# Start-up of batch 0 reordered: interleaved even/odd projections, later value projections, low-part subtractions on GpSimd, separate rotation buffers

A Trainium2 kernel in raw Bass, reviewed for correctness before it was run.

## The reference

~~~python
import numpy as np
import jax
import jax.numpy as jnp
def _softmax(x, axis=-1):
    return jax.nn.softmax(x, axis=axis)
def _gelu(x):
    return jax.nn.gelu(x, approximate=True)
def _silu(x):
    return jax.nn.silu(x)
def _sigmoid(x):
    return jax.nn.sigmoid(x)
def _layernorm(x, axis=-1, eps=1e-05):
    m = jnp.mean(x, axis=axis, keepdims=True)
    v = jnp.var(x, axis=axis, keepdims=True)
    return (x - m) / jnp.sqrt(v + eps)
def _scatter_add(tgt, idx, src, axis=0):
    return tgt.at[idx].add(src)
def _segment_sum(src, seg, n):
    return jax.ops.segment_sum(src, seg, n)
kernel_name = 'mk_seq_postln_d1_jaxref_r4_2717a1'
def setup_inputs(seed: int=0):
    np.random.seed(seed)
    _w = jnp.asarray
    def _L0_attn_setup():
        import jax, jax.numpy as jnp
        import numpy as np
        HIDDEN = 256
        HEADS = 16
        HEAD_DIM = HIDDEN // HEADS
        ROPE_BASE = 10000.0
        def _rope_cos_sin(seq_len, dim):
            inv_freq = 1.0 / ROPE_BASE ** (jnp.arange(0, dim, 2, dtype=jnp.float32) / dim)
            t = jnp.arange(seq_len, dtype=jnp.float32)
            freqs = jnp.einsum('i,j->ij', t, inv_freq)
            emb = jnp.concatenate([freqs, freqs], axis=-1)
            return (jnp.cos(emb), jnp.sin(emb))
        def _apply_rope(x, cos, sin):
            x1, x2 = (x[..., 0::2], x[..., 1::2])
            c = cos[..., :x1.shape[-1]]
            s = sin[..., :x1.shape[-1]]
            return jnp.concatenate([x1 * c - x2 * s, x1 * s + x2 * c], axis=-1)
        key = jax.random.key(seed)
        ks = jax.random.split(key, 9)
        B, S = (4, 512)
        lim = 1.0 / np.sqrt(HIDDEN)
        def lin(kw, kb):
            W = jax.random.uniform(kw, (HIDDEN, HIDDEN), jnp.float32, -lim, lim)
            b = jax.random.uniform(kb, (HIDDEN,), jnp.float32, -lim, lim)
            return (W, b)
        Wq, bq = lin(ks[0], ks[1])
        Wk, bk = lin(ks[2], ks[3])
        Wv, bv = lin(ks[4], ks[5])
        Wo, bo = lin(ks[6], ks[7])
        x = jax.random.normal(ks[8], (B, S, HIDDEN), jnp.float32)
        return {'x': x, 'Wq': Wq, 'bq': bq, 'Wk': Wk, 'bk': bk, 'Wv': Wv, 'bv': bv, 'Wo': Wo, 'bo': bo}
    _L0_attn_in = _L0_attn_setup()
    def _L0_ffn_setup():
        import jax, jax.numpy as jnp
        import numpy as np
        EPS = 1e-05
        def _quantize(W):
            gamma = jnp.mean(jnp.abs(W))
            return jnp.clip(jnp.round(W / (gamma + EPS)), -1.0, 1.0)
        key = jax.random.key(seed)
        k_x, k_w1, k_b1, k_w2, k_b2 = jax.random.split(key, 5)
        n_embd = 256
        d_ff = 4 * n_embd
        B, S = (4, 1024)
        bound1 = 1.0 / np.sqrt(n_embd)
        bound2 = 1.0 / np.sqrt(d_ff)
        x = jax.random.normal(k_x, (B, S, n_embd), dtype=jnp.float32)
        W1 = jax.random.uniform(k_w1, (d_ff, n_embd), jnp.float32, -bound1, bound1)
        b1 = jax.random.uniform(k_b1, (d_ff,), jnp.float32, -bound1, bound1)
        W2 = jax.random.uniform(k_w2, (n_embd, d_ff), jnp.float32, -bound2, bound2)
        b2 = jax.random.uniform(k_b2, (n_embd,), jnp.float32, -bound2, bound2)
        return {'x': x, 'W1': W1, 'b1': b1, 'W2': W2, 'b2': b2}
    _L0_ffn_in = _L0_ffn_setup()
    _d = {'L0_attn_x': _L0_attn_in['x'], 'L0_attn_Wq': _L0_attn_in['Wq'], 'L0_attn_bq': _L0_attn_in['bq'], 'L0_attn_Wk': _L0_attn_in['Wk'], 'L0_attn_bk': _L0_attn_in['bk'], 'L0_attn_Wv': _L0_attn_in['Wv'], 'L0_attn_bv': _L0_attn_in['bv'], 'L0_attn_Wo': _L0_attn_in['Wo'], 'L0_attn_bo': _L0_attn_in['bo'], 'L0_ffn_W1': _L0_ffn_in['W1'], 'L0_ffn_b1': _L0_ffn_in['b1'], 'L0_ffn_W2': _L0_ffn_in['W2'], 'L0_ffn_b2': _L0_ffn_in['b2']}
    _x0 = _d['L0_attn_x']
    _d['L0_attn_x'] = jax.random.normal(jax.random.fold_in(jax.random.key(seed), 1), (16, 1024, 256), dtype=_x0.dtype)
    del _x0
    return _d
def reference(L0_attn_x, L0_attn_Wq, L0_attn_bq, L0_attn_Wk, L0_attn_bk, L0_attn_Wv, L0_attn_bv, L0_attn_Wo, L0_attn_bo, L0_ffn_W1, L0_ffn_b1, L0_ffn_W2, L0_ffn_b2):
    def _L0_attn_ref(x, Wq, bq, Wk, bk, Wv, bv, Wo, bo):
        import jax, jax.numpy as jnp
        import numpy as np
        HIDDEN = 256
        HEADS = 16
        HEAD_DIM = HIDDEN // HEADS
        ROPE_BASE = 10000.0
        def _rope_cos_sin(seq_len, dim):
            inv_freq = 1.0 / ROPE_BASE ** (jnp.arange(0, dim, 2, dtype=jnp.float32) / dim)
            t = jnp.arange(seq_len, dtype=jnp.float32)
            freqs = jnp.einsum('i,j->ij', t, inv_freq)
            emb = jnp.concatenate([freqs, freqs], axis=-1)
            return (jnp.cos(emb), jnp.sin(emb))
        def _apply_rope(x, cos, sin):
            x1, x2 = (x[..., 0::2], x[..., 1::2])
            c = cos[..., :x1.shape[-1]]
            s = sin[..., :x1.shape[-1]]
            return jnp.concatenate([x1 * c - x2 * s, x1 * s + x2 * c], axis=-1)
        B, S, _ = x.shape
        scale = HEAD_DIM ** (-0.5)
        def proj(W, b):
            y = jnp.einsum('bsd,ed->bse', x, W) + b
            return y.reshape(B, S, HEADS, HEAD_DIM).transpose(0, 2, 1, 3)
        q = proj(Wq, bq)
        k = proj(Wk, bk)
        v = proj(Wv, bv)
        cos, sin = _rope_cos_sin(S, HEAD_DIM)
        cos = cos[None, None]
        sin = sin[None, None]
        q = _apply_rope(q, cos, sin) * scale
        k = _apply_rope(k, cos, sin)
        attn = jnp.einsum('bhsd,bhtd->bhst', q, k)
        attn = jax.nn.softmax(attn, axis=-1)
        out = jnp.einsum('bhst,bhtd->bhsd', attn, v)
        out = out.transpose(0, 2, 1, 3).reshape(B, S, HIDDEN)
        return jnp.einsum('bsd,ed->bse', out, Wo) + bo
    def _L0_ffn_ref(x, W1, b1, W2, b2):
        import jax, jax.numpy as jnp
        import numpy as np
        EPS = 1e-05
        def _quantize(W):
            gamma = jnp.mean(jnp.abs(W))
            return jnp.clip(jnp.round(W / (gamma + EPS)), -1.0, 1.0)
        Wq1 = _quantize(W1)
        Wq2 = _quantize(W2)
        h = jax.nn.relu(jnp.einsum('bsd,fd->bsf', x, Wq1) + b1)
        out = jnp.einsum('bsf,df->bsd', h, Wq2) + b2
        return out
    x = L0_attn_x
    x = _layernorm(x + _L0_attn_ref(x, L0_attn_Wq, L0_attn_bq, L0_attn_Wk, L0_attn_bk, L0_attn_Wv, L0_attn_bv, L0_attn_Wo, L0_attn_bo), axis=-1)
    x = _layernorm(x + _L0_ffn_ref(x, L0_ffn_W1, L0_ffn_b1, L0_ffn_W2, L0_ffn_b2), axis=-1)
    return x
_drawn_inputs = setup_inputs
def setup_inputs(seed=0):
    import zlib
    import numpy as np
    out = dict(_drawn_inputs(seed))
    spreads = {}
    factors = {'L0_attn_Wq': 8.0,
     'L0_attn_bq': 8.0,
     'L0_attn_Wk': 8.0,
     'L0_attn_bk': 8.0,
     'L0_attn_Wv': 4.871,
     'L0_ffn_b1': 21.642,
     'L0_ffn_b2': 64.0,
     'L0_attn_bv': 4.683,
     'L0_attn_bo': 2.807}
    for name, (base, spread) in spreads.items():
        noise = np.random.default_rng([zlib.crc32(name.encode()), seed]).standard_normal(out[name].shape)
        drawn = base * np.exp(spread * noise) if base else spread * noise
        out[name] = jnp.asarray(drawn.astype(out[name].dtype))
    for name, factor in factors.items():
        out[name] = (out[name] * factor).astype(out[name].dtype)
    return out
~~~

## The kernel before

This version passed the check below.

Parts that the change does not touch are left out, as marked.

~~~python
import numpy as np
import concourse.bass as bass
from concourse import mybir
from contextlib import ExitStack
B, S, D = 16, 1024, 256
H, HD = 16, 16
F = 1024
P = 128
G = 4
HG = H // G
TQ = S // G
TL = TQ // P
TT = S // P
KC = D // P
FT = F // P
QH = 2
NQ = S // QH
STEPS = QH * TT
VW = HD + 1
PARTS = 2
TERMS = 3
ROWS = TERMS * HD
MROWS = 2
UPPER = P // 2
RING = 3
SC_BANKS = 2
MS_BANKS = 3
HALF = HG // 2
Q_PARTS = [0, 0, 1]
K_PARTS = [0, 1, 0]
EPS = 1e-5
Q_SCALE = HD ** -0.5
NS1 = HG * TT * 2
OWN_STEPS = 4
HALF_TILES = NS1 // QH
IN_WAIT = 12
TERNARY_PIECES = 4
JOBS_BEHIND = ("e0", "o0", "v0", "t3a", "f0", "f2", "g0", "g2")
PROJ_JOBS = {1: [{2: "e0", 3: "e1", 4: "o0", 5: "o1", 6: "v0", 7: "v1"}],
             2: [{0: "e0", 1: "e1", 2: "o0", 3: "o1", 4: "v0", 5: "v1"}, {8: "e0", 9: "e1", 10: "o0", 11: "o1", 12: "v0", 13: "v1"}]}
TAIL_JOBS = {0: "t3a", 1: "t3b", 6: "t4", 8: "f0", 9: "f1", 10: "f2", 11: "f3", 12: "g0", 13: "g1", 14: "g2", 15: "g3"}
SPLIT_STEP = 14
SECOND_SPLIT_STEP = 5
RECIP_AT = (10, 3)
FIRST_NORM = {(1, 1): "sum 0", (1, 2): "sum 1", (1, 3): "stats 0", (3, 2): "stats 1", (3, 3): "moments 0"}
SECOND_SUMS = {(15, 1): "sum 0", (15, 2): "sum 1"}
LAST_PERIOD = 11
LAST_JOBS = {0: "t3a", 1: "t3b", 6: "t4", 7: "f0", 8: "f1", 9: "f2", 10: "f3", 13: "g0", 14: "g1", 15: "g2", 16: "g3"}
LAST_FIRST_NORM = {(1, 1): "sum 0", (1, 2): "sum 1", (2, 1): "stats 0", (2, 3): "stats 1", (3, 0): "moments 0"}
LAST_SECOND_NORM = {(16, 1): "sum 0", (16, 2): "sum 1", (17, 1): "stats 0", (17, 3): "stats 1", (18, 0): "moments 0"}
LAST_RECIP_AT = (3, 3)
LAST_LOW_AT = (6, 2)
SECOND_NORM = {(0, 1): "stats 0", (0, 3): "stats 1", (2, 0): "moments 0"}
MAXIMA_AT = {(OWN_STEPS, 0): "combine 1", (OWN_STEPS, 1): "turn 1",
# ... lines 55 to 92 left out
    own = 4 * OWN_STEPS
    for n in range(own):
        tiles = []
        for i in [begin + n] + ([begin + own + n % 4] if n % 4 == n // 4 else []):
            tiles.append((0, 0, at, i))
            at += 1
        parts.append(tiles)
    return parts
FIRST_TILES = in_first_unit()
FIRST_ORDER = [*range(0, HALF_TILES, 2), *range(1, HALF_TILES, 2)]
def maxima_of(b, g, part):
    if part is None:
        return None
    kind, qh = part.split()[0], int(part.split()[1])
    ahead = 1 - qh
    return kind, b + (g + ahead) // G, (g + ahead) % G, qh
def tile_of(n):
    k, upper = n // 4, n % 4 < 2
    return HALF * upper + k // (TT // 2) % HALF, k // TT * (TT // 2) + k % (TT // 2), n % 2
# ... lines 112 to 118 left out
def build(nc, x, xt, wqk, bqk, wv, bvc, wo, bo, w1, b1, w2, b2, rope, ident, out):
# ... lines 120 to 122 left out
    ALU = mybir.AluOpType
    ACT = mybir.ActivationFunctionType
    AX = mybir.AxisListType
    qk_d = nc.dram_tensor("qk_parts", (B, 2, D, PARTS, S), fp32).ap()
    v_d = nc.dram_tensor("v_ones", (B, G, P, TT * HG * VW), fp32).ap()
    at_d = nc.dram_tensor("attention", (B, G, P, S), fp32).ap()
    rd_d = nc.dram_tensor("reciprocals", (B, G, H, TQ), fp32).ap()
    m_d = nc.dram_tensor("maxima", (B, G, QH, MROWS, HG * S), fp32).ap()
    with ExitStack() as ctx:
        def sb(name, shape, dt=fp32):
            return ctx.enter_context(nc.sbuf_tensor(name, shape, dt))
        def pb(name, shape):
            return ctx.enter_context(nc.psum_tensor(name, shape, fp32))
        def sem(name):
            return ctx.enter_context(nc.semaphore(name))
# ... lines 138 to 195 left out
        ve2 = sb("ve2", [P, TL])
        rstd2 = sb("rstd2", [P, TL])
        wqk_raw = rot[:, :, :, :].rearrange("p i a t -> p (i a t)")
        wv_raw = os_[:, :, :].rearrange("p i t -> p (i t)")
        sc = [pb(f"sc{i}", [P, NQ]) for i in range(SC_BANKS)]
        ms = [pb(f"ms{i}", [P, 512]) for i in range(MS_BANKS)]
        ob = pb("ob", [P, NQ])
        job = [pb(f"job{i}", [P, 512]) for i in range(2)]
        free_banks = sc + ms
        first_banks = {"e": job, "o": sc, "v": ms}
        first_x = [xt_sb, xn, xb, y]
        first_r = [xt_r] + [[part[:, 2 * n:2 * n + 2, :] for part in hid_r] for n in range(G - 1)]
        steady_rot = [rot[:, :, i, :] for i in range(2)]
        first_rot = [steady_rot, [part[:, :, :] for part in hid]] * 2
        first_parts = [parts, w1_sb[:, :, :].rearrange("p i (e a t) -> p i e a t", e=2, a=PARTS),
                       w2_sb[:, :, :].rearrange("p (i n) d -> p i (n d)", i=2).rearrange("p i (e a t) -> p i e a t", e=2, a=PARTS), parts]
        raw_again = [h1b[:, :, :].rearrange("p t f -> p (t f)"), h1_f[:, :], *(part[:, :, :].rearrange("p n t -> p (n t)") for part in hid),
                     *(part[:, :, :].rearrange("p t f -> p (t f)") for part in (xn, xb, y, y2))]
        scratch = qa[2][:, :, :].rearrange("p h t -> p (h t)")
        flat = "p i t -> p (i t)"
        low_heads, low_scale = ev_sb[:, :, :].rearrange(flat), od_sb[:, :, :].rearrange(flat)
        mid_heads, mid_scale = os_[:, 0, :], os_[:, 1, :]
        high_heads = oc[:, :, :].rearrange(flat)
# ... lines 219 to 240 left out
            xn_loaded xb_done h1b_done y2_done stats2_done moments2_done var2_done rstd2_done centred res_done out_stored first_high
            h1_high zeros_made more_weights low_den_loaded low_inverted low_kept low_loaded low_done
            mid_den_loaded mid_inverted mid_kept mid_loaded mid_done den_turned den_inverted spread_done high_scaled""".split()
        s = {n: sem(n) for n in names}
        qk_loaded = [sem(f"qk_loaded{i}") for i in range(RING + 1)]
        v_loaded = [sem(f"v_loaded{i}") for i in range(2)]
        first_stored = [sem(f"first_stored{i}") for i in range(G)]
        first_loaded = [sem(f"first_loaded{i}") for i in range(G)]
        at_stored = [sem(f"at_stored{i}") for i in range(QH)]
        def upto(b, g, each, n):
            return b * (G * each) + (g * each + n)
        block = ctx.enter_context(nc.Block())
        QK_DMAS = 2 * 2 * TERMS
        def slot_of(b, g):
            if b == B - 1 and g >= 2:
                return RING if g == 2 else (b * G + 2) % RING
            return (b * G + g) % RING
        def loads_of(b, g):
            if b == B - 1 and g >= 2:
# ... lines 260 to 276 left out
        def result_of(b, g):
            return {(B - 1, 2): late[:, 3], (B - 1, G - 1): y}.get((b, g), y2)
        def half_of(tokens, half):
            return tokens[:, :].rearrange("p (k h i) -> p k h i", h=2, i=UPPER)[:, :, half, :]
        def table_of(g):
            return (cs_sb[:, i, g * TQ:(g + 1) * TQ].unsqueeze(1).broadcast_to([P, 2, TQ]) for i in range(2))
        def rotate_even(wait, engine, b, g, into=steady_rot):
            cos, sin = table_of(g)
            wait_used(wait, s["roped"], upto(b, g, 2, 0))
            wait_used(wait, s["parts_done"], upto(b, g, 1, 0) if b else g - 1)
            wait.wait_ge(s["even_taken"], upto(b, g, 2, 2))
            engine.tensor_tensor(into[0], ev_sb[:, :, :], cos, ALU.mult).then_inc(s["products"], 1)
            engine.tensor_tensor(into[1], ev_sb[:, :, :], sin, ALU.mult).then_inc(s["products"], 1)
        def rotate_odd(wait, engine, b, g):
            tt = engine.tensor_tensor
            cos, sin = table_of(g)
            wait.wait_ge(s["odd_taken"], upto(b, g, 2, 2))
            tt(os_[:, :, :], od_sb[:, :, :], sin, ALU.mult).then_inc(s["products"], 1)
            tt(oc[:, :, :], od_sb[:, :, :], cos, ALU.mult).then_inc(s["products"], 1)
        def add_products(wait, engine, b, g, into=steady_rot, out_=parts):
            tt = engine.tensor_tensor
            wait.wait_ge(s["products"], upto(b, g, 4, 4))
            if b == 0 and g == G - 1:
                wait.wait_ge(first_stored[0], 32)
            elif b == 1 and g == 0:
                wait.wait_ge(first_stored[G - 1], 64)
            elif b:
                wait_used(wait, s["parts_stored"], parts_stored_before(b, g))
            tt(out_[:, :, 0, 0, :], into[0], os_[:, :, :], ALU.subtract)
            tt(out_[:, :, 1, 0, :], into[1], oc[:, :, :], ALU.add)
            tt(into[0], into[0], os_[:, :, :], ALU.subtract).then_inc(s["roped"], 1)
            tt(into[1], into[1], oc[:, :, :], ALU.add).then_inc(s["roped"], 1)
        def split(wait, engine, b, g):
            tt = engine.tensor_tensor
            wait.wait_ge(s["roped"], upto(b, g, 2, 2))
            tt(parts[:, :, :, 1, :], rot[:, :, :, :], parts[:, :, :, 0, :], ALU.subtract).then_inc(s["parts_done"], 1)
        def load_side(queue, i, b, g, tokens, loaded):
            ring, order = ((qa, Q_PARTS), (ka, K_PARTS))[i]
            rows = qk_d[b, i, g * HG * HD:(g + 1) * HG * HD].rearrange("(u h r) a t -> u a r h t", u=2, r=HD)
# ... lines 316 to 321 left out
        def _(sp):
# ... lines 323 to 325 left out
            def proj_in(b, g):
                wait_used(sp, s["xt_low"], upto(b, g, 1, 0))
                sp.dma_start(xt_sb[:, :, :], xt[b].rearrange("(c p) t -> p c t", p=P)[:, :, g * TQ:(g + 1) * TQ]
                             ).then_inc(s["xt_loaded"], 16)
            def v_out(b, g):
                sp.wait_ge(s["v_taken"], upto(b, g, 2, 2))
                sp.dma_start(v_d[b].rearrange("g p n -> p g n")[:, :, g * TL * HG * VW:(g + 1) * TL * HG * VW],
                             v_st[:, :, :, :, :].rearrange("p g t h c -> p g (t h c)")).then_inc(s["v_stored"], 16)
            def parts_out(b, g):
                sp.wait_ge(s["parts_done"], upto(b, g, 1, 1))
                for i in range(2):
                    sp.dma_start(
                        qk_d[b, i].rearrange("(p e) a t -> p (e a) t", e=2)[:, :, g * TQ:(g + 1) * TQ],
                        (parts if b else first_parts[g])[:, i].rearrange("p e a t -> p (e a) t").bitcast(fp32)
                    ).then_inc(s["parts_stored"] if b else first_stored[g], 16)
            def first_heads_out(g):
                sp.wait_ge(s["parts_done"], g + 1)
                first_parts_out(g, 0, P // G)
            def first_parts_out(g, begin, end):
                for i in range(2):
                    sp.dma_start(qk_d[0, i].rearrange("(p e) a t -> p e a t", e=2)[begin:end, :, :, g * TQ:(g + 1) * TQ],
                                 first_parts[g][begin:end, i].bitcast(fp32)).then_inc(first_stored[g], 16)
            def proj_out(b, g):
                v_out(b, g)
# ... lines 350 to 536 left out
                         w1.rearrange("(c p) f -> p c f", p=P)).then_inc(s["w1_loaded"], 16)
            sp.dma_start(prob[1][:, :, :].rearrange("p h q -> p (h q)").rearrange("p (c f) -> p c f", c=FT),
                         w2.rearrange("(c p) f -> p c f", p=P)).then_inc(s["w2_loaded"], 16)
            sp.dma_start(id_sb[:, :], ident).then_inc(s["consts_loaded"], 16)
            sp.dma_start(wo_sb[:, :, :], wo.rearrange("(c p) f -> p c f", p=P)).then_inc(s["consts_loaded"], 16)
            sp.dma_start(bo_sb[:, :], bo.partition_broadcast(P)).then_inc(s["consts_loaded"], 16)
            sp.dma_start(b2_sb[:, :], b2.partition_broadcast(P)).then_inc(s["consts_loaded"], 16)
            sp.dma_start(b1_sb[:, :], b1).then_inc(s["consts_loaded"], 16)
            sp.dma_start(bvc_sb[:, :], bvc).then_inc(s["consts_loaded"], 16)
            v_out(0, 0)
            v_out(0, 1)
            parts_out(0, 0)
            v_out(0, 2)
            first_heads_out(1)
            sp.wait_ge(s["rows_set"], 2)
            for at in range(2):
                sp.wait_ge(first_stored[at], 32)
            load_side(sp, 1, 0, 0, slice(0, NQ), s["first_rows"])
            first_heads_out(2)
            first_parts_out(1, P // G, P)
            v_out(0, 3)
            first_heads_out(3)
            for at in range(2, G):
                sp.wait_ge(first_stored[at], 32)
            load_side(sp, 1, 0, 0, slice(NQ, S), qk_loaded[0])
            for at in range(2, G):
                first_parts_out(at, P // G, P)
            proj_in(1, 0)
            for at in range(1, G):
                sp.wait_ge(first_stored[at], 64)
            sp.wait_ge(s["v_stored"], 16 * G)
            load_v(0, 0)
            sp.wait_ge(s["rows_set"], 2 * RING + 2)
            load_qk(0, 1)
            move_maxima(0, 0, 0)
            sp.wait_ge(s["bias_ready"], 1)
            for piece in range(TERNARY_PIECES):
                columns = slice(piece % 2 * (F // 2), (piece % 2 + 1) * (F // 2))
# ... lines 575 to 582 left out
                batch(b)
            batch(B - 2)
            last_batch()
            sp.wait_ge(s["out_stored"], 16 * B * G)
        @block.tensor
        def _(pe):
            halves = [0]
            turned = [0]
            begun = {}
            def in_halves(banks, terms, phase, first=True, last=True, tell=None):
                if phase == 1 and first:
                    if tell:
                        pe.wait_ge(s[tell[0]], tell[1])
                    else:
                        pe.wait_ge(s["halves_done"], halves[0])
                for n, pair in enumerate(terms):
                    for half in range(2):
                        out_ = half ^ phase
                        stationary, moving = pair[out_]
                        rows = slice(half * UPPER, (half + 1) * UPPER)
                        done = nc.tensor.matmul(banks[out_], stationary[rows], moving[rows],
                                                start=(first and phase == 0 and n == 0),
                                                stop=(last and phase == 1 and n == len(terms) - 1))
                if phase == 0 and last:
                    if tell:
                        done.then_inc(s[tell[0]], 1)
                    else:
                        halves[0] += 1
                        done.then_inc(s["halves_done"], 1)
                return done
            def proj_job(b, g, kind, phase, bank_free, x_parts=xt_r, banks=job):
                if phase == 0 and kind == "e":
                    pe.wait_ge(s["xt_low"], upto(b, g, 1, 1))
                for what, n in bank_free:
                    if not (kind == "v" and phase == 0 and what == "t4_taken"):
                        wait_used(pe, s[what], n)
                terms = []
                for c in range(KC):
                    for wp, xp in ((0, 0), (1, 0), (0, 1)):
                        if kind == "v":
                            terms.append([(x_parts[xp][:, c, i * P:(i + 1) * P], wv_r[wp][:, c, :]) for i in range(2)])
                        else:
                            terms.append([(wqk_r[wp][:, c, i, "eo".index(kind), :], x_parts[xp][:, c, :]) for i in range(2)])
                columns = slice(TQ, 2 * TQ) if kind == "v" else slice(0, TQ)
                last = in_halves([bank[:, columns] for bank in banks[0:2]], terms, phase,
                                 tell=("v_half", upto(b, g, 1, 1)) if kind == "v" else None)
                full = {"e": "even", "o": "odd", "v": "v"}[kind]
                if phase == 0:
                    return bank_free
                last.then_inc(s[full + "_ready"], 1)
                return [(full + "_taken", upto(b, g, 2, 2))]
            def tail_job(b, g, name, phase, bank_free):
                banks = [bank[:, 0:TQ] for bank in job]
                if phase == 0:
                    if name[0:2] == "t3" and name != "t3b":
# ... lines 638 to 658 left out
                return [("t3_taken", upto(b, g, TL, TL))]
            def first_layer(b, g, group, phase, bank_free):
                if phase == 0:
                    pe.wait_ge(s["split_low"], upto(b, g, 1, 1))
# ... lines 663 to 673 left out
            def second_terms(hidden):
                return [[(hid_r[part][:, f, tl * P:(tl + 1) * P], w2_sb[:, f, :]) for tl in range(TL)]
                        for f in hidden for part in range(2)]
            def second_layer(b, g, phase, hidden, bank_free):
                banks = [bank[:, 0:TQ] for bank in job]
                for what, n in bank_free:
# ... lines 680 to 687 left out
            facing = {}
            def cross(pairs, outs, terms, phase, start=False, stop=False, tell=None):
                for pair in pairs:
                    if pair in facing and facing[pair][0] != phase:
                        pe.wait_ge(s["halves_done"], facing[pair][1])
                for n, sides in enumerate(terms):
                    for half in range(2):
# ... lines 695 to 800 left out
            def scores(b, g, st_, j, tiles):
# ... lines 802 to 810 left out
                maximum(tiles)
            def weigh(b, g, st_, begin=0, end=NQ):
                qh, tt = st_ // TT, st_ % TT
                values = values_of(b, g, qh)
# ... lines 815 to 825 left out
                if end == NQ:
                    last.then_inc(s["pv_done"], 1)
            def weigh_before(b, g, st_, first, begin, end):
                if st_ > 0:
                    weigh(b, g, st_ - 1, begin, end)
                elif not (first and g == 0):
                    weigh(b + (g - 1) // G, (g - 1) % G, STEPS - 1, begin, end)
            def run(job_, free):
                stage, at, name = job_
                if stage == "proj":
# ... lines 836 to 841 left out
                return tail_job(*at, name, int(name == "t3b"), free)
            def batch(b, tail=True, last=False, first=False):
                free = [("bias_folded", 1), ("thr_half", 1)] + ([("ternary_done", 2 * TERNARY_PIECES)] if b else []) + ([("t6_taken", upto(b, 0, TL, -G * TL))] if tail else [])
                for g in range(G):
# ... lines 846 to 858 left out
                                elif last and g * STEPS + st_ == 61:
                                    low_output(2, 1)
                            if jobs and j == (1 if behind else 3):
                                weigh_before(b, g, st_, first, 0, NQ)
                            elif not jobs and j % 2 == 1:
                                weigh_before(b, g, st_, first, j // 2 * (NQ // 2), (j // 2 + 1) * (NQ // 2))
                return free
            pe.wait_ge(s["ones_set"], 1)
            pe.wait_ge(s["weights_low"], 1)
            frees = {"e": [], "o": [], "v": []}
            for g in range(G):
                for kind in ("e", "o", "v"):
                    if (g, kind) == (0, "v"):
                        pe.wait_ge(s["weights_low"], 2)
                    frees[kind] = whole(proj_job, 0, g, kind, frees[kind], first_r[g], first_banks[kind])
            for name in ("even_taken", "odd_taken", "v_taken"):
                pe.wait_ge(s[name], 2 * G)
            pe.wait_ge(s["first_rows"], 16 * QK_DMAS)
            for i, n in enumerate(FIRST_ORDER):
                if i == HALF_TILES // 2:
                    pe.wait_ge(qk_loaded[0], loads_of(0, 0))
                if i == HALF_TILES // 2 + len(free_banks):
                    pe.wait_ge(s["abs_summed"], 2)
                    nc.tensor.matmul(job[0][:, 0:2], ones[:, :], asum[:, :], start=True, stop=True).then_inc(s["sums_ready"], 1)
                    pe.wait_ge(s["consts_loaded"], 96)
                    pe.wait_ge(s["bias_spread"], KC)
                    for c in range(KC):
                        last = nc.tensor.matmul(job[1][:, 0:D], y2[:, c, 0:P], wo_sb[:, c, :], start=(c == 0), stop=(c == KC - 1))
                    last.then_inc(s["bias_ready"], 1)
                wait_used(pe, s["s1_taken"], i + 1 - len(free_banks))
                j, qt, kh = tile_of(n)
                nc.tensor.matmul(free_banks[i % len(free_banks)][:, :], operand(qa, 0, 0, j, ROWS)[:, qt * P:(qt + 1) * P],
                                 operand(ka, 0, 0, j, ROWS)[:, kh * 512:(kh + 1) * 512], start=True, stop=True
# ... lines 892 to 939 left out
        def _(act):
# ... lines 941 to 943 left out
            def exps(b, g, st_, j):
# ... lines 945 to 948 left out
                nc.scalar.activation(prob[st_ % 2][:, j, :], sc[upto(b, g, HG * STEPS, n) % SC_BANKS][:, :], ACT.Exp
                                     ).then_inc(s["exp_done"], 1)
            def take_outputs(b, g, qh, begin=0, end=NQ):
                if begin == 0:
                    act.wait_ge(s["pv_done"], upto(b, g, STEPS, (qh + 1) * TT))
# ... lines 954 to 994 left out
            def tail_job(b, g, name):
                if name == "t4" and b >= B - 2:
                    take_turned(b, g, [bank[:, 0:TQ] for bank in job], h1_t[0])
                elif name == "t4":
                    act.wait_ge(s["t4_ready"], upto(b, g, 1, 1))
                    for at in projected(b + 1, g):
                        act.wait_ge(s["v_half"], upto(*at, 1, 1))
                    wait_used(act, s["split_low"], upto(b, g, 1, 0))
                    for half in range(2):
                        nc.scalar.activation(half_of(h1_f, half), job[half][:, 0:TQ].rearrange("p (k i) -> p k i", i=UPPER),
                                             ACT.Copy).then_inc(s["t4_taken"], 1)
                elif name in ("f1", "f3"):
                    take_hidden(b, g, int(name[1]) - 1, job[0][:, 0:TQ])
            def take_turned(b, g, banks, high):
                act.wait_ge(s["t4_ready"], upto(b, g, 1, 1))
                for half in range(2):
# ... lines 1011 to 1019 left out
            def finish_rest(job_):
                stage, at, name = job_
                if name in ("f1", "f3"):
                    take_hidden(*at, int(name[1]), job[0][:, TQ:2 * TQ])
            def batch(b, tail=True, first=False):
                for g in range(G):
                    for st_ in range(STEPS):
# ... lines 1027 to 1052 left out
                high = w[0][:, :, :, :, :].rearrange("p c i e m -> p (c i e m)") if w is wqk_r else (
                    w[0][:, :, :].rearrange("p c f -> p (c f)"))
                nc.scalar.activation(high, raw, ACT.Copy).then_inc(s["weights_high"], 1)
            nc.scalar.activation(bqk_sb[:, 0, :], bqk_sb[:, 0, :], ACT.Copy, scale=Q_SCALE).then_inc(s["bias_scaled"], 1)
            split_first(1)
            split_first(2)
            act.wait_ge(s["ones_set"], 1)
            act.wait_ge(s["bias_scaled"], 1)
            for g in range(G):
                for name in ("e1", "o1", "v1"):
                    proj_job(0, g, name, (0, 1), first_banks[name[0]])
                    if name == "o1":
                        if g == 0:
                            split_first(3)
                        else:
                            round_first(g - 1)
                        if g == G - 1:
                            for at in range(2):
                                act.wait_ge(first_stored[at], 32)
                            load_side(act, 0, 0, 0, slice(0, NQ), s["first_rows"])
            round_first(G - 1)
            for n in range(2):
                act.wait_ge(s[("w1_loaded", "w2_loaded")[n]], 16)
                wait_used(act, s["abs_summed"], n)
                nc.scalar.activation(scratch, prob[n][:, :, :].rearrange("p h q -> p (h q)"),
                                     ACT.Abs, accum_out=asum[:, n:n + 1]).then_inc(s["abs_summed"], 1)
            for at in range(2, G):
                act.wait_ge(first_stored[at], 32)
            load_side(act, 0, 0, 0, slice(NQ, S), qk_loaded[0])
            split_x(1, 0)
            act.wait_ge(s["consts_loaded"], 96)
            batch(0, tail=False, first=True)
            batch(1)
            for b in range(2, B - 2):
                batch(b)
            batch(B - 2)
            batch(B - 1)
            take_outputs(B - 1, G - 1, 1)
# ... lines 1091 to 1101 left out
        def _(dve):
            def maximum(tiles):
                for b, g, at, n in tiles:
# ... lines 1105 to 1108 left out
                    nc.vector.reduce_max(mxp[(b * G + g) % 2][:, kh, j * TT + qt:j * TT + qt + 1], ms[upto(b, g, NS1, at) % MS_BANKS][:, :], AX.X
                                         ).then_inc(s["s1_taken"], 1)
            def take_maxima(kind, b, g, qh):
                tiles = slice(qh * TT // QH, (qh + 1) * TT // QH)
                if kind == "combine":
# ... lines 1114 to 1131 left out
            def take_key_half(b, g, name):
                if name == "v1":
                    dve.wait_ge(s["v_ready"], upto(b, g, 1, 1))
                    wait_used(dve, s["v_stored"], upto(b, g, 16, 0))
                    nc.vector.tensor_copy(v_st[:, :, 1, :, 0:HD], job[1][:, TQ:TQ + D].rearrange("p (g h c) -> p g h c", g=G, h=HG)
                                          ).then_inc(s["v_taken"], 1)
                elif name in ("e1", "o1"):
                    eo = "eo".index(name[0])
# ... lines 1140 to 1243 left out
            def last_batch():
                b = B - 1
                for st_ in range(G * STEPS):
                    g = st_ // STEPS
                    for part in range(4):
# ... lines 1249 to 1267 left out
                        for stage, at, name in last_jobs(st_):
                            if name in ("f1", "f3") and part in (1, 2):
                                p = part - 1
                                take_hidden(*at, int(name[1]) - 1 + p, job[1][:, p * TQ:(p + 1) * TQ])
            def batch(b, tail=True, tail_before=True):
                for g in range(G):
                    before = b - 1 + (g - 1) // G, (g - 1) % G
# ... lines 1275 to 1294 left out
            def add_first(g):
                into = first_rot[g]
                dve.wait_ge(s["products"], 4 * g + 4)
                nc.vector.tensor_tensor(into[0], into[0], os_[:, :, :], ALU.subtract).then_inc(s["roped"], 1)
                nc.vector.tensor_tensor(into[1], into[1], oc[:, :, :], ALU.add).then_inc(s["roped"], 1)
            def split_first(g):
                dve.wait_ge(s["xt_high"], g + 1)
                nc.vector.tensor_tensor(first_r[g][1][:, :, :], first_x[g][:, :, :], first_r[g][0][:, :, :], ALU.subtract
                                        ).then_inc(s["xt_low"], 1)
            def first_low(g):
                out_ = first_parts[g]
                dve.wait_ge(s["first_high"], g + 1)
                for e in range(2):
                    last = nc.vector.tensor_tensor(out_[:, :, e, 1, :], first_rot[g][e], out_[:, :, e, 0, :], ALU.subtract)
                last.then_inc(s["parts_done"], 1)
            nc.vector.memset(mx[:, :], 0.0).then_inc(s["mx_cleared"], 1)
            def first_maxima(begin, end):
                for i in range(begin, end):
                    j, qt, kh = tile_of(FIRST_ORDER[i])
                    dve.wait_ge(s["s1_ready"], i + 1)
                    nc.vector.reduce_max(mxp[0][:, kh, j * TT + qt:j * TT + qt + 1], free_banks[i % len(free_banks)][:, :], AX.X).then_inc(s["s1_taken"], 1)
            nc.vector.memset(ob[:, :], 0.0).then_inc(s["ob_zero"], 1)
            nc.vector.memset(v_st[:, :, :, :, :].rearrange("p g t h c -> p (g t h c)"), 1.0)
            nc.vector.memset(ones[:, :], 1.0).then_inc(s["ones_set"], 1)
            for n, (w, raw) in enumerate(((wqk_r, wqk_raw), (wv_r, wv_raw))):
                high, low = (part[:, :, :, :, :].rearrange("p c i e m -> p (c i e m)") if n == 0 else
                             part[:, :, :].rearrange("p c f -> p (c f)") for part in w)
                dve.wait_ge(s["weights_high"], n + 1)
                nc.vector.tensor_tensor(low, raw, high, ALU.subtract).then_inc(s["weights_low"], 1)
            dve.wait_ge(s["ones_set"], 1)
            dve.wait_ge(s["rope_loaded"], 16)
            for g in range(G):
                if g == 0:
                    dve.wait_ge(s["xt_low"], 2)
                    split_first(2)
                rotate_even(dve, nc.vector, 0, g, first_rot[g])
                dve.wait_ge(s["weights_low"], 2)
                rotate_odd(dve, nc.vector, 0, g)
                if g == 0:
                    split_first(3)
                if g > 0:
                    first_low(g - 1)
                add_first(g)
            first_low(G - 1)
            dve.wait_ge(s["consts_loaded"], 96)
            for c in range(KC):
                nc.vector.tensor_scalar(y2[:, c, 0:P], ones[:, :], bvc_sb[:, c:c + 1], None, ALU.mult
                                        ).then_inc(s["bias_spread"], 1)
            first_maxima(0, HALF_TILES)
            dve.wait_ge(s["mx_cleared"], 1)
            for kind in ("combine", "turn"):
                take_maxima(kind, 0, 0, 0)
            dve.wait_ge(s["abs_summed"], 2)
            dve.wait_ge(s["sums_ready"], 1)
            nc.vector.tensor_scalar(thr[:, 1, :], job[0][:, 0:2], 1.0 / (D * F), EPS, ALU.mult, ALU.add
                                    ).then_inc(s["thr_half"], 1)
            dve.wait_ge(s["thr_half"], 1)
            nc.vector.tensor_scalar(thr[:, 0, :], thr[:, 1, :], 0.5, None, ALU.mult).then_inc(s["thr_half"], 1)
            dve.wait_ge(s["thr_half"], 2)
            nc.vector.tensor_scalar(thr[:, 1, :], thr[:, 0, :], -1.0, None, ALU.mult).then_inc(s["thresholds_set"], 1)
            dve.wait_ge(s["bias_ready"], 1)
            nc.vector.tensor_tensor(bo_sb[:, :], job[1][:, 0:D], bo_sb[:, :], ALU.add).then_inc(s["bias_folded"], 1)
            maximum([(0, 0, n, n) for n in range(HALF_TILES, HALF_TILES + IN_WAIT)])
            batch(0, tail=False, tail_before=False)
# ... lines 1359 to 1365 left out
            dve.wait_ge(s["den_turned"], 1)
            nc.vector.reciprocal(high_rden, ms[2][:, 0:HG * NQ // P]).then_inc(s["den_inverted"], 1)
            dve.wait_ge(s["spread_done"], 1)
            dve.wait_ge(s["o_taken"], B * G * QH)
            for n in range(2):
                columns = slice(n * TQ, (n + 1) * TQ)
                nc.vector.tensor_tensor(high_heads[:, columns], sc[0][:, columns], at_st[1][:, columns], ALU.mult).then_inc(s["high_scaled"], 1)
            late_sums(2)
            late_moments(2)
# ... lines 1375 to 1398 left out
        def _(pool):
            def add_bias(b, g, src_done, n, src, bias, dst, used, done):
# ... lines 1401 to 1404 left out
                last.then_inc(s[done], 1)
            def split_first(g):
                pool.wait_ge(s["xt_high"], g + 1)
                nc.gpsimd.tensor_tensor(first_r[g][1][:, :, :], first_x[g][:, :, :], first_r[g][0][:, :, :], ALU.subtract
# ... lines 1409 to 1542 left out
            def unit(b, g, tail, tail_before):
# ... lines 1544 to 1587 left out
                if (b, g) == (0, 2):
                    ternary(0, TERNARY_PIECES - 1)
                    ternary(1, 0)
                    ternary(1, 1)
                if prepared(b, g)[0] >= 0:
                    normalise(*prepared(b, g))
            def batch(b, tail=True, tail_before=True):
                for g in range(G):
                    unit(b, g, tail, tail_before)
            nc.gpsimd.memset(half_sb[:, :], -0.5).then_inc(s["powers_set"], 1)
            nc.gpsimd.memset(eps_sb[:, :], EPS).then_inc(s["powers_set"], 1)
            nc.gpsimd.memset(zeros[:, :], 0.0).then_inc(s["powers_set"], 1)
            pool.wait_ge(s["powers_set"], 3)
            for i in range(2 * RING + 2):
                if i == 0:
                    split_first(0)
                    split_first(1)
                    pool.wait_ge(s["xt_low"], 2)
                base = i % 2 * UPPER
                nc.gpsimd.memset(ka[i // 2][base + ROWS - HD:base + UPPER, :, :].bitcast(fp32), 1.0).then_inc(s["rows_set"], 1)
                pool.wait_ge(s["rows_set"], i + 1)
            split_x(1, 0)
            pool.wait_ge(s["xt_low"], G + 1)
            pool.wait_ge(s["consts_loaded"], 96)
            pool.wait_ge(s["rope_loaded"], 16)
            pool.wait_ge(s["powers_set"], 3)
            split_maxima(0, 0, 0)
            pool.wait_ge(s["bias_folded"], 1)
# ... lines 1616 to 1633 left out
def rope_table():
# ... lines 1635 to 1640 left out
    return np.ascontiguousarray(np.tile(table, (H, 1, 1, 1)).astype(np.float32))
def kernel(**inputs):
# ... lines 1643 to 1668 left out
    args = [nc.dram_tensor(n, v.shape, mybir.dt.from_np(v.dtype), kind="ExternalInput").ap() for n, v in arrays.items()]
    args.append(nc.dram_tensor("out", (B, S, D), mybir.dt.float32, kind="ExternalOutput").ap())
# ... lines 1671 to 1674 left out
~~~

## The change

The change shortens the path from the first projections to the first score tiles. PE issues both first phases of the even and odd projections before their second phases, so the half-array wait is hidden. The value projections follow later: two of them run between score tiles, and groups 1 to 3 use the `job` banks. Three of the four low-part subtractions move from VectorE to GpSimd, each group rotates into its own buffers, and SP and ScalarE reorder their stores and loads so that the first query and key rows go out first.

~~~diff
--- before.py
+++ after.py
@@ -98,8 +98,10 @@
             at += 1
         parts.append(tiles)
     return parts
 FIRST_TILES = in_first_unit()
+FIRST_LOW_AT = {4: (0,), 5: (1, 2)}
+FIRST_VALUES_AT = {6: 2, 14: 3}
 FIRST_ORDER = [*range(0, HALF_TILES, 2), *range(1, HALF_TILES, 2)]
 def maxima_of(b, g, part):
     if part is None:
         return None
@@ -201,13 +203,13 @@
         ms = [pb(f"ms{i}", [P, 512]) for i in range(MS_BANKS)]
         ob = pb("ob", [P, NQ])
         job = [pb(f"job{i}", [P, 512]) for i in range(2)]
         free_banks = sc + ms
-        first_banks = {"e": job, "o": sc, "v": ms}
+        first_banks = {"e": job, "o": sc}
         first_x = [xt_sb, xn, xb, y]
         first_r = [xt_r] + [[part[:, 2 * n:2 * n + 2, :] for part in hid_r] for n in range(G - 1)]
         steady_rot = [rot[:, :, i, :] for i in range(2)]
-        first_rot = [steady_rot, [part[:, :, :] for part in hid]] * 2
+        first_rot = [steady_rot] + [[part[:, :, :] for part in pair] for pair in (hid, (ao, ar), (att_t, h1))]
         first_parts = [parts, w1_sb[:, :, :].rearrange("p i (e a t) -> p i e a t", e=2, a=PARTS),
                        w2_sb[:, :, :].rearrange("p (i n) d -> p i (n d)", i=2).rearrange("p i (e a t) -> p i e a t", e=2, a=PARTS), parts]
         raw_again = [h1b[:, :, :].rearrange("p t f -> p (t f)"), h1_f[:, :], *(part[:, :, :].rearrange("p n t -> p (n t)") for part in hid),
                      *(part[:, :, :].rearrange("p t f -> p (t f)") for part in (xn, xb, y, y2))]
@@ -246,8 +248,10 @@
         v_loaded = [sem(f"v_loaded{i}") for i in range(2)]
         first_stored = [sem(f"first_stored{i}") for i in range(G)]
         first_loaded = [sem(f"first_loaded{i}") for i in range(G)]
         at_stored = [sem(f"at_stored{i}") for i in range(QH)]
+        def v_banks(g):
+            return job if g else ms
         def upto(b, g, each, n):
             return b * (G * each) + (g * each + n)
         block = ctx.enter_context(nc.Block())
         QK_DMAS = 2 * 2 * TERMS
@@ -282,9 +286,10 @@
             return (cs_sb[:, i, g * TQ:(g + 1) * TQ].unsqueeze(1).broadcast_to([P, 2, TQ]) for i in range(2))
         def rotate_even(wait, engine, b, g, into=steady_rot):
             cos, sin = table_of(g)
             wait_used(wait, s["roped"], upto(b, g, 2, 0))
-            wait_used(wait, s["parts_done"], upto(b, g, 1, 0) if b else g - 1)
+            if b:
+                wait.wait_ge(s["parts_done"], upto(b, g, 1, 0))
             wait.wait_ge(s["even_taken"], upto(b, g, 2, 2))
             engine.tensor_tensor(into[0], ev_sb[:, :, :], cos, ALU.mult).then_inc(s["products"], 1)
             engine.tensor_tensor(into[1], ev_sb[:, :, :], sin, ALU.mult).then_inc(s["products"], 1)
         def rotate_odd(wait, engine, b, g):
@@ -542,27 +547,26 @@
             sp.dma_start(bo_sb[:, :], bo.partition_broadcast(P)).then_inc(s["consts_loaded"], 16)
             sp.dma_start(b2_sb[:, :], b2.partition_broadcast(P)).then_inc(s["consts_loaded"], 16)
             sp.dma_start(b1_sb[:, :], b1).then_inc(s["consts_loaded"], 16)
             sp.dma_start(bvc_sb[:, :], bvc).then_inc(s["consts_loaded"], 16)
-            v_out(0, 0)
-            v_out(0, 1)
             parts_out(0, 0)
-            v_out(0, 2)
             first_heads_out(1)
             sp.wait_ge(s["rows_set"], 2)
             for at in range(2):
                 sp.wait_ge(first_stored[at], 32)
             load_side(sp, 1, 0, 0, slice(0, NQ), s["first_rows"])
+            v_out(0, 0)
             first_heads_out(2)
-            first_parts_out(1, P // G, P)
-            v_out(0, 3)
             first_heads_out(3)
             for at in range(2, G):
                 sp.wait_ge(first_stored[at], 32)
             load_side(sp, 1, 0, 0, slice(NQ, S), qk_loaded[0])
-            for at in range(2, G):
+            v_out(0, 1)
+            for at in range(1, G):
                 first_parts_out(at, P // G, P)
+            v_out(0, 2)
             proj_in(1, 0)
+            v_out(0, 3)
             for at in range(1, G):
                 sp.wait_ge(first_stored[at], 64)
             sp.wait_ge(s["v_stored"], 16 * G)
             load_v(0, 0)
@@ -588,14 +592,14 @@
         def _(pe):
             halves = [0]
             turned = [0]
             begun = {}
-            def in_halves(banks, terms, phase, first=True, last=True, tell=None):
+            def in_halves(banks, terms, phase, first=True, last=True, tell=None, met=None):
                 if phase == 1 and first:
                     if tell:
                         pe.wait_ge(s[tell[0]], tell[1])
                     else:
-                        pe.wait_ge(s["halves_done"], halves[0])
+                        pe.wait_ge(s["halves_done"], met or halves[0])
                 for n, pair in enumerate(terms):
                     for half in range(2):
                         out_ = half ^ phase
                         stationary, moving = pair[out_]
@@ -609,9 +613,9 @@
                     else:
                         halves[0] += 1
                         done.then_inc(s["halves_done"], 1)
                 return done
-            def proj_job(b, g, kind, phase, bank_free, x_parts=xt_r, banks=job):
+            def proj_job(b, g, kind, phase, bank_free, x_parts=xt_r, banks=job, met=None):
                 if phase == 0 and kind == "e":
                     pe.wait_ge(s["xt_low"], upto(b, g, 1, 1))
                 for what, n in bank_free:
                     if not (kind == "v" and phase == 0 and what == "t4_taken"):
@@ -624,9 +628,9 @@
                         else:
                             terms.append([(wqk_r[wp][:, c, i, "eo".index(kind), :], x_parts[xp][:, c, :]) for i in range(2)])
                 columns = slice(TQ, 2 * TQ) if kind == "v" else slice(0, TQ)
                 last = in_halves([bank[:, columns] for bank in banks[0:2]], terms, phase,
-                                 tell=("v_half", upto(b, g, 1, 1)) if kind == "v" else None)
+                                 tell=("v_half", upto(b, g, 1, 1)) if kind == "v" else None, met=met)
                 full = {"e": "even", "o": "odd", "v": "v"}[kind]
                 if phase == 0:
                     return bank_free
                 last.then_inc(s[full + "_ready"], 1)
@@ -864,22 +868,33 @@
                                 weigh_before(b, g, st_, first, j // 2 * (NQ // 2), (j // 2 + 1) * (NQ // 2))
                 return free
             pe.wait_ge(s["ones_set"], 1)
             pe.wait_ge(s["weights_low"], 1)
-            frees = {"e": [], "o": [], "v": []}
+            frees = {"e": [], "o": []}
             for g in range(G):
-                for kind in ("e", "o", "v"):
-                    if (g, kind) == (0, "v"):
-                        pe.wait_ge(s["weights_low"], 2)
-                    frees[kind] = whole(proj_job, 0, g, kind, frees[kind], first_r[g], first_banks[kind])
-            for name in ("even_taken", "odd_taken", "v_taken"):
-                pe.wait_ge(s[name], 2 * G)
+                met = {}
+                for kind in ("e", "o"):
+                    proj_job(0, g, kind, 0, frees[kind], first_r[g], first_banks[kind])
+                    met[kind] = halves[0]
+                for kind in ("e", "o"):
+                    frees[kind] = proj_job(0, g, kind, 1, [], first_r[g], first_banks[kind], met[kind])
+            def first_values(g):
+                free = frees["e"] if g == 1 else [("v_taken", 2 * g)] if g > 1 else []
+                whole(proj_job, 0, g, "v", free, first_r[g], v_banks(g))
+            pe.wait_ge(s["weights_low"], 2)
+            first_values(0)
+            first_values(1)
+            pe.wait_ge(s["odd_taken"], 2 * G)
+            pe.wait_ge(s["v_taken"], 2)
             pe.wait_ge(s["first_rows"], 16 * QK_DMAS)
             for i, n in enumerate(FIRST_ORDER):
                 if i == HALF_TILES // 2:
                     pe.wait_ge(qk_loaded[0], loads_of(0, 0))
+                if i in FIRST_VALUES_AT:
+                    first_values(FIRST_VALUES_AT[i])
                 if i == HALF_TILES // 2 + len(free_banks):
                     pe.wait_ge(s["abs_summed"], 2)
+                    pe.wait_ge(s["v_taken"], 2 * G)
                     nc.tensor.matmul(job[0][:, 0:2], ones[:, :], asum[:, :], start=True, stop=True).then_inc(s["sums_ready"], 1)
                     pe.wait_ge(s["consts_loaded"], 96)
                     pe.wait_ge(s["bias_spread"], KC)
                     for c in range(KC):
@@ -1058,28 +1073,29 @@
             split_first(2)
             act.wait_ge(s["ones_set"], 1)
             act.wait_ge(s["bias_scaled"], 1)
             for g in range(G):
-                for name in ("e1", "o1", "v1"):
+                for name in ("e1", "o1"):
                     proj_job(0, g, name, (0, 1), first_banks[name[0]])
-                    if name == "o1":
-                        if g == 0:
-                            split_first(3)
-                        else:
-                            round_first(g - 1)
-                        if g == G - 1:
-                            for at in range(2):
-                                act.wait_ge(first_stored[at], 32)
-                            load_side(act, 0, 0, 0, slice(0, NQ), s["first_rows"])
+                if g == 0:
+                    split_first(3)
+                else:
+                    round_first(g - 1)
+            proj_job(0, 0, "v1", (0, 1), v_banks(0))
+            for at in range(2):
+                act.wait_ge(first_stored[at], 32)
+            load_side(act, 0, 0, 0, slice(0, NQ), s["first_rows"])
             round_first(G - 1)
+            proj_job(0, 1, "v1", (0, 1), v_banks(1))
+            for at in range(2, G):
+                act.wait_ge(first_stored[at], 32)
+            load_side(act, 0, 0, 0, slice(NQ, S), qk_loaded[0])
             for n in range(2):
                 act.wait_ge(s[("w1_loaded", "w2_loaded")[n]], 16)
                 wait_used(act, s["abs_summed"], n)
                 nc.scalar.activation(scratch, prob[n][:, :, :].rearrange("p h q -> p (h q)"),
                                      ACT.Abs, accum_out=asum[:, n:n + 1]).then_inc(s["abs_summed"], 1)
-            for at in range(2, G):
-                act.wait_ge(first_stored[at], 32)
-            load_side(act, 0, 0, 0, slice(NQ, S), qk_loaded[0])
+                proj_job(0, 2 + n, "v1", (0, 1), v_banks(2 + n))
             split_x(1, 0)
             act.wait_ge(s["consts_loaded"], 96)
             batch(0, tail=False, first=True)
             batch(1)
@@ -1303,8 +1319,9 @@
                                         ).then_inc(s["xt_low"], 1)
             def first_low(g):
                 out_ = first_parts[g]
                 dve.wait_ge(s["first_high"], g + 1)
+                dve.wait_ge(s["parts_done"], g)
                 for e in range(2):
                     last = nc.vector.tensor_tensor(out_[:, :, e, 1, :], first_rot[g][e], out_[:, :, e, 0, :], ALU.subtract)
                 last.then_inc(s["parts_done"], 1)
             nc.vector.memset(mx[:, :], 0.0).then_inc(s["mx_cleared"], 1)
@@ -1331,16 +1348,14 @@
                 dve.wait_ge(s["weights_low"], 2)
                 rotate_odd(dve, nc.vector, 0, g)
                 if g == 0:
                     split_first(3)
-                if g > 0:
-                    first_low(g - 1)
                 add_first(g)
-            first_low(G - 1)
             dve.wait_ge(s["consts_loaded"], 96)
             for c in range(KC):
                 nc.vector.tensor_scalar(y2[:, c, 0:P], ones[:, :], bvc_sb[:, c:c + 1], None, ALU.mult
                                         ).then_inc(s["bias_spread"], 1)
+            first_low(G - 1)
             first_maxima(0, HALF_TILES)
             dve.wait_ge(s["mx_cleared"], 1)
             for kind in ("combine", "turn"):
                 take_maxima(kind, 0, 0, 0)
@@ -1593,8 +1608,14 @@
                     normalise(*prepared(b, g))
             def batch(b, tail=True, tail_before=True):
                 for g in range(G):
                     unit(b, g, tail, tail_before)
+            def first_low(g):
+                out_ = first_parts[g]
+                pool.wait_ge(s["first_high"], g + 1)
+                for e in range(2):
+                    last = nc.gpsimd.tensor_tensor(out_[:, :, e, 1, :], first_rot[g][e], out_[:, :, e, 0, :], ALU.subtract)
+                last.then_inc(s["parts_done"], 1)
             nc.gpsimd.memset(half_sb[:, :], -0.5).then_inc(s["powers_set"], 1)
             nc.gpsimd.memset(eps_sb[:, :], EPS).then_inc(s["powers_set"], 1)
             nc.gpsimd.memset(zeros[:, :], 0.0).then_inc(s["powers_set"], 1)
             pool.wait_ge(s["powers_set"], 3)
@@ -1602,8 +1623,11 @@
                 if i == 0:
                     split_first(0)
                     split_first(1)
                     pool.wait_ge(s["xt_low"], 2)
+                if i in FIRST_LOW_AT:
+                    for g in FIRST_LOW_AT[i]:
+                        first_low(g)
                 base = i % 2 * UPPER
                 nc.gpsimd.memset(ka[i // 2][base + ROWS - HD:base + UPPER, :, :].bitcast(fp32), 1.0).then_inc(s["rows_set"], 1)
                 pool.wait_ge(s["rows_set"], i + 1)
             split_x(1, 0)
~~~

## The check

The check is the build for the chip, then a run in the instruction-level simulator with its race detector on. The run must end, and the outputs must be finite and agree with the reference within bounds. The ways it can end:

A. it passes
B. a data race: two accesses to the same memory (SBUF, PSUM or DRAM) that nothing orders, a PSUM bank conflict among them
C. a semaphore race: a wait that different increments can meet, or an increment or clear that is not ordered with a wait and can change what the wait sees
D. deadlock or hang: instructions wait on each other for ever, whether the build finds the cycle, the simulator stops, or the run times out
E. NaN or inf turns up in an output or on the way
F. wrong values: finite, but they differ from the reference by more than the check allows
G. a read of memory that was never written or still holds another tile's data, or an access out of bounds
H. the build refuses the kernel: no space, an operand or instruction that the hardware rules do not allow, or a check of the builder such as low-precision accumulation
I. the chip stops the program with an error

## The review, before the run

**Even/odd phases (PE).** Phase 0 of `e` writes `job`, phase 0 of `o` writes `sc`, then phase 1 of each waits on its own `met[kind]`. The two `halves_done` increments come from PE in program order, so reaching `met["e"]` means that `e` has finished. An `o` matmul still in flight touches only `sc`. Bank reuse is waited for in phase 0 through `frees[kind]`, so `[]` in phase 1 is safe. No `odd_taken` of group g-1 depends on `e` of group g.

**Value banks.**
- g=0 uses `ms`. PE waits `v_taken` >= 2 and `odd_taken` >= 8 before the score tiles reuse `ms` and `sc`.
- g=1 uses `job` after `even_taken` >= 8.
- g=2 waits `v_taken` >= 4 and g=3 waits >= 6.
- The sums and bias matmuls into `job` wait `v_taken` >= 2*G = 8. All these increments come from ScalarE in order.

**Progress, i=6.** `v_taken` >= 4 needs ScalarE's v1 of g=1. That needs `v_stored` >= 16 from `v_out(0, 0)`, which SP reaches after `first_stored[0..1]` >= 32. Those stores need `parts_done` 1 and 2 from Pool, which needs `first_high` 1 and 2. ScalarE gives `first_high` 1 to 3 before it blocks on any `first_stored`.

**Progress, i=14.** `v_taken` >= 6 needs `first_stored[2..3]` >= 32, hence `parts_done` >= 4. VectorE makes that increment before `first_maxima`. `v_out(0, 1)` then supplies `v_stored` 32.

**Progress, i=21.** `abs_summed` >= 2 and `v_taken` >= 8 need only `v_out(0, 2)`, which precedes `proj_in`. No cycle appears.

**`parts_done`.** Pool increments to 1, 2, 3 in order. VectorE waits `s["parts_done"], g` with g=3 before making it 4, so no wait can be met by the wrong increment.

**Pool's reads in `first_low`.** It waits `first_high` >= g+1, so ScalarE's high part is complete. ScalarE must itself have waited for `roped`, which orders VectorE's rotation transitively.

**Dropped `parts_done` wait for b=0.** It protected `rot` and `hid` when groups 2 and 3 reused them. `first_rot` now has four distinct pairs. Batch 1 still waits `parts_done` >= 4 before writing `rot`.

**`parts` used by g=0 and g=3.** ScalarE waits `first_stored[0]` >= 32 before `round_first(G - 1)`. VectorE's low write follows `first_high` >= 4. Batch 1 waits `first_stored[G - 1]` >= 64.

**Store counts.** SP sees each `first_stored[1..3]` reach 32 before issuing the remaining rows, so a wait for 32 cannot be met by the second pair. `v_stored` DMAs are serial, because each new `v_taken` pair follows the earlier store.

**Later reuse.** `hid` returns as a `raw_again` destination only after SP has waited `parts_done` >= 4 and `bias_ready`. `w1_sb` and `w2_sb` are rewritten after `first_stored` >= 64. The `hid_r` slices are last read at i=14, before `bias_ready` at i=21.

**Row memsets.** Pool's later ones are covered by `rows_set` >= 2 and >= 8.

**Shapes and numerics.** The Pool subtraction has the form and operand kinds of its existing `split_first`. `TQ` and `D` are both 256, so token-major and feature-major [128, 2, 256] buffers both fit the rotation. The arithmetic is unchanged.

**Least trusted.** The borrowed `(ao, ar), (att_t, h1)` have hidden declarations. They must be fp32, three-dimensional and idle during start-up. `wo_sb` is multiplied with fp32 `y2`, which suggests that `att_t` is fp32. SP and Pool pass `parts_done` >= 4 and `bias_folded` before the opening batch uses these buffers. The hidden `split_x(1, 0)` must wait on a count that the later values still reach, and `v_ready` reaches 4 as before.

A 0.82, B 0.06, C 0.02, D 0.04, E 0.01, F 0.02, G 0.01, H 0.02, I 0.00

Forecast: A

## The result

The version failed with a data race.

~~~text
RaceCondition: Serialization hazard (Pool instruction with Q7 core 2 writing SBUF partitions 32-47 then Pool instruction with Q7 core 0 writing SBUF partitions 32-47): the earlier instruction is Pool instruction #16 and engine Pool is only synchronized with Pool instructions through #14 when the current instruction issues; two Q7 cores both reading, or both writing, the same 16 SBUF partitions at the same time can corrupt data and hang the Pool engine (seen on trn2 hardware). Make the Pool engine wait for the earlier instruction's completion before it issues the current one.
Earlier instruction:
I-65430 :  PL TensorTensor out=[dt.float32r@parts_set+768:[[2048, 128], [1024, 2], [1, 256]]] in=[dt.float32@rot_set+256:[[1024, 128], [512, 2], [1, 256]], dt.float32r@parts_set+512:[[2048, 128], [1024, 2], [1, 256]]] op=AluOpType.subtract  update:S[parts_done]++1
Current instruction:
I-65431 :  PL Memset out=[dt.float32@ka2_set+65536:[[2048, 32], [1, 2048]]] mode=Const constant=1065353216  update:S[rows_set]++1
~~~

## The repair

A later version passed the same check. Against the failing version:

~~~diff
--- before.py
+++ after.py
@@ -1621,18 +1621,19 @@
             pool.wait_ge(s["powers_set"], 3)
             for i in range(2 * RING + 2):
                 if i == 0:
                     split_first(0)
                     split_first(1)
                     pool.wait_ge(s["xt_low"], 2)
                 if i in FIRST_LOW_AT:
                     for g in FIRST_LOW_AT[i]:
                         first_low(g)
+                        pool.wait_ge(s["parts_done"], g + 1)
                 base = i % 2 * UPPER
                 nc.gpsimd.memset(ka[i // 2][base + ROWS - HD:base + UPPER, :, :].bitcast(fp32), 1.0).then_inc(s["rows_set"], 1)
                 pool.wait_ge(s["rows_set"], i + 1)
             split_x(1, 0)
             pool.wait_ge(s["xt_low"], G + 1)
             pool.wait_ge(s["consts_loaded"], 96)
             pool.wait_ge(s["rope_loaded"], 16)
             pool.wait_ge(s["powers_set"], 3)
             split_maxima(0, 0, 0)
~~~

## Why

**Which instructions the message names.** The current instruction writes `ka2_set+65536` with 32 rows of 2048 elements. Since 65536 / 2048 = 32, this is `ka[2]` from partition 32. The loop computes `base = i % 2 * UPPER` and writes `ka[i // 2][base + ROWS - HD:base + UPPER, :, :]`. With ROWS = 48, HD = 16 and UPPER = 64, `ka[2]` with base 0 is trip i = 4, on partitions 32 to 63.

The earlier instruction is a subtract that writes `parts_set+768` and increments `parts_done`. In `parts` the strides are 1024 for i, 512 for e and 256 for the part, so 768 is e = 1, part 1. Its input `rot_set+256` is `rot[:, :, 1, :]`. It is therefore the last subtract of `first_low(0)`, which `FIRST_LOW_AT = {4: (0,), 5: (1, 2)}` places at the top of trip 4.

**Order of events.**
- Trip 3 ends with `pool.wait_ge(s["rows_set"], i + 1)`, so Pool is synchronized through that memset.
- Trip 4 then issues the two subtracts of `first_low(0)`, each on all 128 partitions. The message has Pool synchronized through #14 and names #16 as the earlier instruction, which fits two unwaited subtracts, #15 and #16.
- The memset of `ka[2]` follows with no wait between.

The two instructions write different tensors. The conflict is over partitions and cores. The message gives partitions 32-47 to Q7 core 2 in the 128-partition subtract and to core 0 in the memset that starts at partition 32. That assignment is consistent with cores being counted from the memset's start partition, which is an inference. Core 0 can start the memset as soon as its own share of the subtract is done, while core 2 is still writing its share.

**What the old code did.** In the version before, the only Pool instructions in this loop besides the row memsets were those of `split_first(0)` and `split_first(1)`, and `pool.wait_ge(s["xt_low"], 2)` followed them before the first memset. Each memset was followed by its own `rows_set` wait. The change inserted more full-width instructions and no matching wait.

**The repair.** The one added line, `pool.wait_ge(s["parts_done"], g + 1)`, stands after each `first_low(g)`. `parts_done` is attached to the second subtract, and each core reaches that one only after the first. Reaching g + 1 therefore means both subtracts have finished on all cores. VectorE cannot meet the wait early, because its own `first_low` holds at `dve.wait_ge(s["parts_done"], g)` with g = 3. This is a real ordering, so it cures the fault.

In trip 5 the wait for 3 is needed for the same reason, since a memset of partitions 96-127 follows full-width subtracts. The wait for 2 between `first_low(1)` and `first_low(2)` separates two full-width instructions, and this hazard does not seem to call for it. A version without it was not run.

**Unrelated lines.** The PE phase order, the value-bank changes, the SP and ScalarE reordering and the new rotation buffers stayed as they were in the passing version.

**Not settled.** The detector stopped at trip 4, so a failure at trip 5 was not run separately. How often the two cores would truly overlap is not shown.

## On a chip

The fault can do harm there: the tool message says that two Q7 cores writing the same 16 partitions at once can corrupt data and hang the Pool engine, and that this was seen on trn2 hardware. The Trainium skill ("GPSIMD Engine Reference") supports the mechanism, stating that successive Pool instructions do not hold the eight cores to each other, though its measured case is a stale read. How likely the harm is in this kernel is not shown.

## The review in hindsight

The review gave B 0.06 and forecast a pass. The step that went wrong is "Row memsets. Pool's later ones are covered by `rows_set` >= 2 and >= 8." Both counts are SP's waits before its loads, and the line says nothing of what orders Pool's own instructions against each other.

A second line came close: "The Pool subtraction has the form and operand kinds of its existing `split_first`." It compared operands but not surroundings. The existing calls are followed by `pool.wait_ge(s["xt_low"], 2)` before the memset, and each memset by `pool.wait_ge(s["rows_set"], i + 1)`. The counts they wait for come from Pool's own instructions, so what these waits order is Pool against itself.

Listing Pool's instructions around trip 4 with partition ranges would have shown the gap: a wait, a subtract on 0-127, a subtract on 0-127, then a memset on 32-63 with no wait. The skill page on GpSimd says that consecutive Pool instructions are no barrier between its cores. It also gives core k partitions 16k to 16k+15 of every instruction, so the core numbers in the message could not be read from it; the hint in the code was the old waits between memsets.

The other engines' orderings and semaphore counts that the review worked through raised no objection in the repaired run, which left them unchanged.

## What to carry to other kernels

When work moves onto GpSimd, list its instructions in order with their partition ranges, and look for a wait on the earlier one's completion between instructions that cover different ranges, even if they touch different tensors. A full-width instruction followed by one that starts at another partition can put two Q7 cores on the same 16 partitions. Where the old code has an engine wait on its own semaphore, find out what that wait protects before inserting instructions beside it.
